# A change to a kernel

A Trainium2 kernel in Tile. Each change is traced through the code before it is run; then its result is given, and at the end why.

## The inputs

From the reference program:

~~~python
kernel_name = 'mk_gnn_resnorm_d1_gnn_r8_220b8f'
_drawn_inputs = setup_inputs
def setup_inputs(seed: int=0):
    np.random.seed(seed)
    _w = jnp.asarray
    def _rec_inputs():
        import jax
        import jax.numpy as jnp
        _gk = jax.random.key(seed)
        x = -0.0005121 + 1.001 * jax.random.normal(jax.random.fold_in(_gk, 1), (6250, 64), jnp.float32)
        _s = jax.random.randint(jax.random.fold_in(_gk, 2), (100000,), 0, 6250, jnp.int32)
        _d = jax.random.randint(jax.random.fold_in(_gk, 3), (100000,), 0, 6250, jnp.int32)
        _loop = jnp.arange(6250, dtype=jnp.int32)
        src = jnp.concatenate([_s, _d, _loop])
        dst = jnp.concatenate([_d, _s, _loop])
        _o = jnp.argsort(dst, stable=True)
        src = src[_o]
        dst = dst[_o]
        edge_attr_64 = -8.16379e-05 + 0.999858 * jax.random.normal(jax.random.fold_in(_gk, 11), (206250, 64), jnp.float32)
        return (x, src, dst, edge_attr_64)
    x, src, dst, edge_attr_64 = _rec_inputs()
    def _L0_gnn_setup():
        import jax, jax.numpy as jnp
        import numpy as np
        N = 6250
        EG = 200000
        IN = 64
        OUT = 64
        H = 4
        D = OUT // H
        key = jax.random.key(seed)
        ks = jax.random.split(key, 12)
        s = 1.0 / np.sqrt(IN)
        return {'x': jax.random.normal(ks[0], (N, IN), jnp.float32), 'edge_attr': jax.random.normal(ks[1], (EG, IN), jnp.float32), 'edge_index': jax.random.randint(ks[2], (2, EG), 0, N, jnp.int32), 'Wq': jax.random.uniform(ks[3], (OUT, IN), jnp.float32, -s, s), 'bq': jax.random.uniform(ks[4], (OUT,), jnp.float32, -s, s), 'Wk': jax.random.uniform(ks[5], (OUT, IN), jnp.float32, -s, s), 'bk': jax.random.uniform(ks[6], (OUT,), jnp.float32, -s, s), 'We': jax.random.uniform(ks[7], (OUT, IN), jnp.float32, -s, s), 'be': jax.random.uniform(ks[8], (OUT,), jnp.float32, -s, s), 'Wv': jax.random.uniform(ks[9], (OUT, IN), jnp.float32, -s, s), 'bv': jax.random.uniform(ks[10], (OUT,), jnp.float32, -s, s)}
    _L0_gnn_all = _L0_gnn_setup()
    _L0_gnn_in = {k: v for k, v in _L0_gnn_all.items() if k in ('Wq', 'bq', 'Wk', 'bk', 'We', 'be', 'Wv', 'bv')}
    del _L0_gnn_all
    return {'x': x, 'src': src, 'dst': dst, 'edge_attr_64': edge_attr_64, 'L0_gnn_Wq': _L0_gnn_in['Wq'], 'L0_gnn_bq': _L0_gnn_in['bq'], 'L0_gnn_Wk': _L0_gnn_in['Wk'], 'L0_gnn_bk': _L0_gnn_in['bk'], 'L0_gnn_We': _L0_gnn_in['We'], 'L0_gnn_be': _L0_gnn_in['be'], 'L0_gnn_Wv': _L0_gnn_in['Wv'], 'L0_gnn_bv': _L0_gnn_in['bv']}
def setup_inputs(seed=0):
    import zlib
    import numpy as np
    out = dict(_drawn_inputs(seed))
    spreads = {}
    factors = {'L0_gnn_bq': 2.919}
    for name, (base, spread) in spreads.items():
        noise = np.random.default_rng([zlib.crc32(name.encode()), seed]).standard_normal(out[name].shape)
        drawn = base * np.exp(spread * noise) if base else spread * noise
        out[name] = jnp.asarray(drawn.astype(out[name].dtype))
    for name, factor in factors.items():
        out[name] = (out[name] * factor).astype(out[name].dtype)
    return out
~~~

## The kernel

This version passes the check below. Parts that the changes do not touch are left out, as marked.

~~~python
from contextlib import ExitStack
import concourse.bass as bass
import concourse.tile as tile
from concourse import mybir
from concourse._compat import with_exitstack
F32 = mybir.dt.float32
BF16 = mybir.dt.bfloat16
I32 = mybir.dt.int32
AF = mybir.ActivationFunctionType
OP = mybir.AluOpType
AX = mybir.AxisListType
P = 128
N = 6250
C = 64
H = 4
D = C // H
E = 206250
T = -(-E // P)
G = 8
NG = -(-T // G)
STEPS = [(g, 2) for g in range(0, NG - 8, 2)] + [(g, 1) for g in range(NG - 8, NG)]
NS = len(STEPS)
NR2 = 112
LG = 2
RG = 16
NB = 50
NR = P * NB
RING = 8
STEP = 31
SLACK = 27
BATCHES = 16, 32, 47
KEYS = 26 * 8
W = 42
CB = 10
KVB = 5
XG = 4
THIRD = 4
TB = 4
PAD = N
SPARE = N + 1
TABLES = 4
BIG = N // P
REST = N - BIG * P
def tiles_of(g):
    return min(G, T - g * G)
def tiles_in(s):
    return sum(tiles_of(g) for g in groups_of(s))
def groups_of(s):
    return range(STEPS[s][0], STEPS[s][0] + STEPS[s][1])
LAST = NS - 8 - 1
PAIRS = [*range(LAST + 1), *range(LAST + 1, NS - 3, 2)]
TARGET = {p: p + (2 if p <= LAST else 3) for p in PAIRS}
def picks_in(p):
    return p in PAIRS
def second_of(s):
    return s if s <= LAST else s - 1 if s - 1 in PAIRS else None
def picks_third(s):
    return picks_in(s) and s % THIRD == 0 and STEPS[TARGET[s]][1] == 2
def is_picked(g, j):
    s = max(s for s in range(NS) if STEPS[s][0] <= g)
    n = tiles_of(g)
    return any(TARGET[p] == s and g == groups_of(s)[-1] and j >= n - 2 - picks_third(p) for p in PAIRS)
ROWED = 6
ROWS = 8
COLUMN = 2 * G - 4
def is_rowed(s):
    return s % ROWED == 0 and 2 * ROWED <= s < NS - 8
def about_where(g):
    return STEP * g + g // 32
def layer_norm(nc, pool, acc, p, b):
    mean = pool.tile([P, b], F32, name="mean")[:p]
    nc.vector.tensor_reduce(mean, acc, axis=AX.X, op=OP.add)
    nc.vector.tensor_scalar(mean, mean, 1.0 / C, None, op0=OP.mult)
    nc.vector.tensor_sub(acc, acc, mean[:, :, None].to_broadcast([p, b, C]))
    sq = pool.tile([P, b, C], F32, name="sq")[:p]
    nc.scalar.activation(sq, acc, AF.Square)
    var = pool.tile([P, b], F32, name="var")[:p]
# ... lines 78 to 83 left out
def tile_gnn(ctx: ExitStack, tc: tile.TileContext, x, xT, wT, bias, beT, weT, eT, src, dst, dst_rows,
             src_rows, out):
    nc = tc.nc
    consts = ctx.enter_context(tc.tile_pool(name="consts", bufs=1))
    dram = ctx.enter_context(tc.tile_pool(name="dram", bufs=1, space=bass.MemoryType.DRAM))
    ctx.enter_context(tc.manual_schedule())
    kv_tab = dram.tile([NR, 2 * C], F32, name="kv_tab")
    q3_tab = dram.tile([NR, 3 * C], BF16, name="q3_tab")
    kv_v = kv_tab.rearrange("(p b) c -> p b c", p=P)
    q3_v = q3_tab.rearrange("(p b) (i c) -> p b i c", p=P, i=3)
    src_i = consts.tile([P, T], I32, name="src_i")
    dst_i = consts.tile([P, T], I32, name="dst_i")
    kvs = [consts.tile([P, 2 * G, 2 * C], F32, name=f"kv{i}") for i in range(KVB)]
    def kv_of(g):
        s = max(s for s in range(NS) if STEPS[s][0] <= g)
        j = (g - STEPS[s][0]) * G
        return kvs[s % KVB][:, j:j + G, :]
    diff = consts.tile([P, P], I32, name="diff")
    nc.gpsimd.iota(diff, pattern=[[1, P]], base=0, channel_multiplier=-1)
    col_i = consts.tile([P, P], I32, name="col_i")
    nc.gpsimd.iota(col_i, pattern=[[1, P]], base=0, channel_multiplier=0)
    row_i = consts.tile([P, 1], I32, name="row_i")
    nc.gpsimd.iota(row_i, pattern=[[0, 1]], base=0, channel_multiplier=1)
    ident = consts.tile([P, P], F32, name="ident")
    ident_b = consts.tile([P, P], BF16, name="ident_b")
    row = consts.tile([P, 1], F32, name="row")
    row3 = consts.tile([P, 1], F32, name="row3")
    row50 = consts.tile([P, P], F32, name="row50")
    block2 = consts.tile([P, NB, 2], BF16, name="block2")
    row_b = consts.tile([P, 1], BF16, name="row_b")
    minus_row3 = consts.tile([P, 1], F32, name="minus_row3")
    one_p = consts.tile([P, 1], F32, name="one_p")
    ones_b = consts.tile([3, P], BF16, name="ones_b")
    key = consts.tile([P, T, 2], BF16, name="key")
    key_i = consts.tile([P, KEYS], I32, name="key_i")
    base = consts.tile([2, NR2], I32, name="base")
    above = consts.tile([P, 7, 32], F32, name="above")
    below = consts.tile([P, 7, 32], F32, name="below")
    key_rows = consts.tile([NR2, 2, G * P], BF16, name="key_rows")
    n_wide = consts.tile([1, 1], I32, name="n_wide")
    we_sb = consts.tile([P, 2 * C], F32, name="we_sb")
    be_p = consts.tile([3, G, C], BF16, name="be_p")
    wkv = consts.tile([P, 2, 2 * C], F32, name="wkv")
    bkv_p = consts.tile([3, G // 2, 2 * C], BF16, name="bkv_p")
    parts = consts.tile([P, NB, 3, C], BF16, name="parts")
    be_all = consts.tile([P, C], F32, name="be_all")
    minus_b = consts.tile([P, P], BF16, name="minus_b")
    acc = consts.tile([P, RING, 4, C], F32, name="acc")
    loads = ctx.enter_context(tc.tile_pool(name="loads", bufs=4))
    windows = ctx.enter_context(tc.tile_pool(name="windows", bufs=8))
    ET, QW, at = {}, {}, {}
    def fetch_edges(q):
        lo, hi = q * LG * G // 2, min((q + 1) * LG * G, T) // 2
        et = loads.tile([P, LG * G // 2, P], F32, name="et")
        nc.sync.dma_start(et[:, :hi - lo, :], eT[:, lo:hi, :])
        for g in range(q * LG, min((q + 1) * LG, NG)):
            ET[g] = et[:, (g % LG) * G // 2:(g % LG + 1) * G // 2, :]
    def fetch_queries(g):
        if g % RG == 0:
            for i in range(2):
                _, vs = nc.values_load_multi_w_load_instructions(
                    base[i:i + 1, g // 2:(g + RG) // 2], engines=[mybir.EngineType.SP], min_val=0,
                    max_val=N, skip_runtime_bounds_check_because="the least of some destinations")
                for k, v in enumerate(vs):
                    at[g + 2 * k + i] = v
        QW[g] = windows.tile([3 * W, C], BF16, name="qw")
        nc.sync.dma_start(QW[g], q3_tab[bass.ds(at[g], W), :].rearrange("n (i c) -> (n i) c", i=3))
    with tc.tile_pool(name="nodes", bufs=1) as nodes, \
            tc.tile_pool(name="chunks", bufs=3) as chunks, \
            tc.tile_pool(name="npsum", bufs=4, space=bass.MemoryType.PSUM) as npsum:
        nc.vector.memset(acc, 0.0)
        about_i = nodes.tile([NG // 2, 2], I32, name="about_i")
        nc.gpsimd.iota(about_i, pattern=[[STEP, 2]], base=0, channel_multiplier=2 * STEP)
        from_i = nodes.tile([P, 7, 32], I32, name="from_i")
        nc.gpsimd.iota(from_i, pattern=[[32 * STEP + 1, 7], [STEP, 32]], base=P - SLACK,
                       channel_multiplier=0)
        block_i = nodes.tile([P, NB, 2], I32, name="block_i")
        nc.gpsimd.iota(block_i, pattern=[[1, NB], [0, 2]], base=0, channel_multiplier=0)
        over_i = nodes.tile([P, 6], I32, name="over_i")
        nc.gpsimd.iota(over_i, pattern=[[-16, 6]], base=-16, channel_multiplier=1)
        three_i = nodes.tile([P, W], I32, name="three_i")
        nc.gpsimd.iota(three_i, pattern=[[-3, W]], base=-3, channel_multiplier=1)
        src_x = nodes.tile([P, XG * G], I32, name="src_x")
        nc.scalar.dma_start(src_x, src[:, :XG * G])
        w_sb = nodes.tile([C + 1, 3 * C], F32, name="w_sb")
        nc.sync.dma_start(w_sb[:C, :], wT)
        nc.sync.dma_start(w_sb[C:C + 1, :], bias)
        xT_sb = nodes.tile([C + 1, NR], F32, name="xT_sb")
        rows_i = nodes.tile([NR2, 2, G * P], I32, name="rows_i")
# ... lines 173 to 181 left out
        bkv = nodes.tile([3, 2 * C], F32, name="bkv")
        nc.sync.dma_start(bkv, bias[:, :2 * C].to_broadcast([3, 2 * C]))
        be_sb = nodes.tile([3, C], F32, name="be_sb")
# ... lines 185 to 189 left out
        XS = [nodes.tile([P, G, C], F32, name=f"xs{g}") for g in range(XG)]
# ... lines 191 to 198 left out
        about = nodes.tile([NG // 2, 2], F32, name="about")
        nc.vector.tensor_copy(about, about_i)
        over = nodes.tile([P, 6], F32, name="over")
        nc.vector.tensor_scalar(over, over_i, -0.5, None, op0=OP.is_gt)
        more32 = nodes.tile([P, 1], F32, name="more32")
        nc.vector.tensor_reduce(more32, over, axis=AX.X, op=OP.add)
        nc.vector.tensor_scalar(about, about, more32[:NG // 2], None, op0=OP.add)
        three = nodes.tile([P, W], F32, name="three")
# ... lines 207 to 216 left out
        def three_parts(out_, values, n, times):
            part = nodes.tile([3, n], BF16, name="part", bufs=2)
            mask = nodes.tile([3, 1], F32, name="mask", bufs=2)
            cut = nodes.tile([3, n], F32, name="cut", bufs=2)
            nc.vector.memset(cut, 0.0)
            for i in range(3):
                nc.vector.tensor_copy(part, values)
                nc.vector.tensor_scalar(mask, row[:3], float(i), None, op0=OP.is_equal)
                nc.vector.scalar_tensor_tensor(cut, part, mask, cut, op0=OP.mult, op1=OP.add)
                if i < 2:
                    nc.vector.tensor_sub(values, values, part)
            nc.vector.tensor_copy(out_, cut[:, None, :].to_broadcast([3, times, n]))
        def weights():
            nc.vector.tensor_scalar(wkv[:, :, :C], wkv[:, :, :C], 1.0 / D ** 0.5, None, op0=OP.mult)
            nc.vector.tensor_scalar(bkv[:, :C], bkv[:, :C], 1.0 / D ** 0.5, None, op0=OP.mult)
            three_parts(bkv_p, bkv, 2 * C, G // 2)
        most = nodes.tile([NR2, 2], F32, name="most")
        least = nodes.tile([NR2, 2], F32, name="least")
        def destinations():
            turned = npsum.tile([2, NR2], F32, name="ps")
# ... lines 237 to 240 left out
            off = nodes.tile([NG // 2, 2], F32, name="off")
# ... lines 242 to 246 left out
            wide = nodes.tile([NR2, 1], F32, name="wide")
            nc.vector.tensor_reduce(wide, most, axis=AX.X, op=OP.add)
            one = nodes.tile([NR2, 1], F32, name="one")
# ... lines 250 to 254 left out
        def masks():
            nc.vector.tensor_scalar(from_i, from_i, P - 1, None, op0=OP.bitwise_and)
            from_f = nodes.tile([P, 7, 32], F32, name="from_f")
            nc.vector.tensor_copy(from_f, from_i)
            nc.vector.tensor_scalar(above, from_f, row, None, op0=OP.is_le)
            nc.vector.tensor_scalar(below, from_f, row, None, op0=OP.is_gt)
        q3 = nodes.tile([P, NB, 3, C], BF16, name="q3")
        for i in range(NB // CB):
            bs = slice(i * CB, (i + 1) * CB)
            kv_sb = chunks.tile([P, CB, 2 * C], F32, name="kv_sb")
            for b in range(0, CB, 2):
                ps = npsum.tile([P, 2, 2 * C], F32, name="ps")
# ... lines 267 to 285 left out
        def rest_of_q():
            q, two = late.pop(0)
            nc.scalar.activation(q3[:, two, 1], q, AF.Copy)
            nc.vector.tensor_sub(q3[:, two, 2], q, q3[:, two, 1])
        for i in range(NB // CB):
            for b in range(0, CB, 2):
                two = slice(i * CB + b, i * CB + b + 2)
                ps = npsum.tile([P, 2, 2 * C], F32, name="ps")
# ... lines 294 to 305 left out
            bs = slice(i * CB, (i + 1) * CB)
            nc.sync.dma_start(q3_v[:, bs], q3[:, bs])
        three_parts(be_p, be_sb, C, G)
        masks()
        pw = npsum.tile([1, 1], F32, name="ps")
# ... lines 311 to 314 left out
        def x_turned(g, h):
            tp = npsum.tile([P, 2, P], F32, name="tp", bufs=2)
            for u in range(2):
                j = 4 * h + 2 * u
                nc.tensor.transpose(tp[:, u, :], XS[g][:, j:j + 2, :].rearrange("p j c -> p (j c)"),
                                    ident)
            xe = nodes.tile([P, 2, P], F32, name="xe", bufs=2)
            nc.scalar.activation(xe, tp, AF.Copy)
            return xe
        def first_kv(g, h, xe):
            pv = npsum.tile([P, 4, 2 * C], F32, name="pv", bufs=2)
            nc.tensor.matmul(pv, ones_b, bkv_p, start=True, stop=False, skip_group_check=True)
            for u in range(2):
                nc.tensor.matmul(pv[:, 2 * u:2 * u + 2, :], xe[:, u, :], wkv, start=False,
                                 stop=u == 1, skip_group_check=True)
            nc.scalar.activation(kv_of(g)[:, 4 * h:4 * h + 4, :], pv, AF.Copy)
        halves = []
        def parts_of_x(b):
            n = min(TB, NB - b)
            px = npsum.tile([P, 2, 2 * C], F32, name="ps").rearrange("p i (j c) -> p (i j) c", j=2)
            px = px[:, :n]
            for u in range(n):
                nc.tensor.transpose(px[:, u, :], xT_sb[:C, (b + u) * P:(b + u + 1) * P],
                                    ident[:C, :C])
            nc.scalar.activation(parts[:, b:b + n, 0], px, AF.Copy)
            nc.vector.tensor_sub(px, px, parts[:, b:b + n, 0])
            halves.append((px, b, n))
        def rest_of_x():
            px, b, n = halves.pop(0)
            nc.scalar.activation(parts[:, b:b + n, 1], px, AF.Copy)
            nc.vector.tensor_sub(parts[:, b:b + n, 2], px, parts[:, b:b + n, 1])
        order = [(g, h) for g in range(XG) for h in range(2)]
        blocks = list(range(0, NB, TB))
        xe = x_turned(*order[0])
        for i, gh in enumerate(order):
            following = x_turned(*order[i + 1]) if i + 1 < len(order) else None
            for b in blocks[2 * i:2 * i + 2]:
                parts_of_x(b)
# ... lines 353 to 356 left out
    def edge_values(pe, et, n, biased=False):
        if not biased:
            nc.tensor.matmul(pe[:, :n, :], ones_b, be_p[:, :n, :], start=True, stop=False,
                             skip_group_check=True)
        for u in range(n // 2):
            nc.tensor.matmul(pe[:, 2 * u:2 * u + 2, :], et[:, u, :], we_sb, start=False,
                             stop=u == n // 2 - 1, skip_group_check=True)
    def keys(t0):
        n = min(KEYS, T - t0)
        nc.vector.tensor_scalar(key_i[:, :n], dst_i[:, t0:t0 + n], P - 1, None, op0=OP.bitwise_and)
        nc.vector.tensor_copy(key[:, t0:t0 + n], key_i[:, :n, None].to_broadcast([P, n, 2]))
    def gather_kv(g, j):
        t = g * G + j
        nc.gpsimd.indirect_dma_start(
            out=kv_of(g)[:, j, :], out_offset=None, in_=kv_tab[:, :],
            in_offset=bass.IndirectOffsetOnAxis(ap=src_i[:, t:t + 1], axis=0))
    for g in range(XG, 2 * KVB - 2):
        for j in range(G):
            if not is_picked(g, j):
                gather_kv(g, j)
    rv = nc.values_load(n_wide[0:1, 0:1], min_val=0, max_val=NR2 * 4)
    with tc.If(rv == 0) as branch:
        with tc.tile_pool(name="work", bufs=2) as work, \
                tc.tile_pool(name="accp", bufs=1) as accp, \
                tc.tile_pool(name="fixed", bufs=1, space=bass.MemoryType.PSUM) as fixed, \
                tc.tile_pool(name="psum", bufs=1, space=bass.MemoryType.PSUM) as psum:
            TO, OH, PE, PQ, M3, PA = ({} for _ in range(6))
            small = fixed.tile([P, 4 * P], F32, name="small")
            col, *from_b = (small[:, i * C:(i + 1) * C].bitcast(BF16) for i in range(4))
            score_all = small[:, 4 * C:4 * C + 2 * G * H]
            pa = small[:, 5 * C:8 * C].rearrange("p (i c) -> p i c", i=3)
            nc.tensor.transpose(col, row_b[:, 0:1].to_broadcast([P, P]), ident_b)
            src_f = accp.tile([P, PAIRS[-1] + 1, 2], F32, name="src_f")
            full = NS - 8 - 2
            for i in range(2):
                t0 = 3 * 2 * G - 2 + i
                nc.vector.tensor_copy(src_f[:, :full, i],
                                      src_i[:, t0:t0 + 2 * G * (full - 1) + 1:2 * G])
            for p in PAIRS[full:]:
                t0 = STEPS[TARGET[p]][0] * G + tiles_in(TARGET[p]) - 2
                nc.vector.tensor_copy(src_f[:, p], src_i[:, t0:t0 + 2])
            thirds = [s for s in range(NS) if picks_third(s)]
            src_f3 = accp.tile([P, len(thirds)], F32, name="src_f3")
            t0 = (thirds[0] + 3) * 2 * G - 3
            nc.vector.tensor_copy(src_f3, src_i[:, t0:t0 + 2 * G * THIRD * (len(thirds) - 1) + 1:
                                                2 * G * THIRD])
            pick = fixed.tile([P, 4 * P], F32, name="pick")
            rows3 = pick[:, :6 * C].rearrange("p (k i c) -> p k i c", k=2, i=3)
            pe_all = fixed.tile([P, 2 * G, C], F32, name="pe")
            HOT, FAR, X, R3 = {}, {}, {}, {}
            def pairs(ap):
                return ap.rearrange("p (a b) -> p a b", b=2)
            def wanted(s, i):
                return picks_third(s) if i == 2 else picks_in(s)
            def sources(s, i):
                if wanted(s, i):
                    FAR[s, i] = work.tile([P, P], BF16, name="far", bufs=3)
                    nc.scalar.activation(FAR[s, i], row50, AF.Identity, scale=-1.0,
                                         bias=src_f3[:, thirds.index(s):][:, :1] if i == 2 else
                                         src_f[:, s, i:i + 1])
            def sources_turned(s, i):
                if wanted(s, i):
                    nc.tensor.transpose(from_b[i], FAR.pop((s, i)), ident_b)
            def blocks(h):
                return slice(h * NB // 2, (h + 1) * NB // 2)
            def hots(s, i, h):
                if wanted(s, i):
                    HOT[s, i, h] = work.tile([P, NB // 2, P], BF16, name="hot", bufs=5)
                    shape = [P, NB // 2, P // 2, 2]
                    nc.vector.tensor_tensor(
                        HOT[s, i, h].rearrange("p b (a c) -> p b a c", c=2),
                        pairs(from_b[i])[:, None].to_broadcast(shape),
                        block2[:, blocks(h), None, :].to_broadcast(shape), op=OP.is_equal)
            def picks(s, i, h):
                if wanted(s, i):
                    hot = HOT.pop((s, i, h))
                    if i == 2 and h == 0:
                        R3[s] = psum.tile([P, G, P], F32, name="pb")
                    to = (rows3[:, i] if i < 2 else
                          R3[s].rearrange("p g e -> p (g e)")[:, :3 * C].rearrange("p (i c) -> p i c", i=3))
                    for k in range(NB // 2):
                        b = h * NB // 2 + k
                        nc.tensor.matmul(to, hot[:, k, :], parts[:, b], start=b == 0,
                                         stop=b == NB - 1)
            def picked_third(s):
                if picks_third(s):
                    to = R3.pop(s).rearrange("p g e -> p (g e)")[:, :3 * C]
                    nc.vector.tensor_reduce(X[s][:, 0], to.rearrange("p (i c) -> p c i", i=3),
                                            axis=AX.X, op=OP.add)
            def picked(s):
                if picks_in(s):
                    X[s] = work.tile([P, 3, C], F32, name="xp")
                    nc.vector.tensor_reduce(X[s][:, 1:], rows3.rearrange("p k i c -> p k c i"),
                                            axis=AX.X, op=OP.add)
            def picked_turned(s):
                if picks_in(s):
                    room = psum.tile([P, G, P], F32, name="pb")
                    xe = work.tile([P, 2, P], F32, name="xe")
                    nc.tensor.transpose(room[:, 0, :], X[s][:, 1:].rearrange("p k c -> p (k c)"), ident)
                    if picks_third(s):
                        nc.tensor.transpose(room[:C, 1, :], X[s][:, 0], ident)
                    nc.scalar.activation(xe[:, 0], room[:, 0, :], AF.Copy)
                    if picks_third(s):
                        nc.scalar.activation(xe[:C, 1], room[:C, 1, :], AF.Copy)
                    X[s] = xe, room[:, 4:7, :]
            def picked_kv(s):
                if picks_in(s):
                    xe, kv = X.pop(s)
                    lo = 0 if picks_third(s) else 1
                    n = tiles_in(TARGET[s])
                    nc.tensor.matmul(kv[:, lo:], ones_b, bkv_p[:, lo:3], start=True, stop=False,
                                     skip_group_check=True)
                    nc.tensor.matmul(kv[:, 1:], xe[:, 0], wkv, start=False, stop=lo == 1,
                                     skip_group_check=True)
                    if lo == 0:
                        nc.tensor.matmul(kv[:, 0], xe[:C, 1], wkv[:C, 0], start=False, stop=True,
                                         skip_group_check=True)
                    nc.scalar.activation(kvs[TARGET[s] % KVB][:, n - 3 + lo:n, :], kv[:, lo:], AF.Copy)
            def gather(s):
                for g in groups_of(s):
                    for j in range(tiles_of(g)):
                        if is_rowed(s) and (g - STEPS[s][0]) * G + j == COLUMN:
                            continue
                        if not is_picked(g, j):
                            gather_kv(g, j)
            RS, RK = {}, {}
            def fetch_rows(s):
                to = -(-(s + 3) // ROWED) * ROWED
                k = s - (to - 2 - ROWED)
                if not is_rowed(to):
                    return
                if k == 0:
                    RS[to] = work.tile([1, P], I32, name="rs")
                    t = STEPS[to][0] * G + COLUMN
                    nc.sync.dma_start(RS[to], src_rows[t:t + 1, :])
                    RK[to] = work.tile([P, 2 * C], F32, name="rk")
                for lo in range(k * P // ROWED // ROWS * ROWS, (k + 1) * P // ROWED // ROWS * ROWS, ROWS):
                    _, vs = nc.values_load_multi_w_load_instructions(
                        RS[to][:, lo:lo + ROWS], engines=[mybir.EngineType.SP], min_val=0, max_val=N,
                        skip_runtime_bounds_check_because="sources are nodes")
                    for i, v in enumerate(vs):
                        nc.sync.dma_start(RK[to][lo + i:lo + i + 1, :], kv_tab[bass.ds(v, 1), :])
            def rows_fetched(s):
                if is_rowed(s):
                    nc.scalar.activation(kvs[s % KVB][:, COLUMN, :], RK.pop(s), AF.Copy)
            def spread(g):
                pb = psum.tile([P, G, P], F32, name="pb")
                for b in range(0, tiles_of(g), 4):
                    nc.tensor.matmul(pb[:, b:b + 4, :],
                                     ident_b[:NR2, g // 2:g // 2 + 1].to_broadcast([NR2, P]),
                                     key_rows[:, g % 2, b * P:(b + 4) * P], start=True, stop=True)
                return pb
            def edges(s, k):
                g = STEPS[s][0] + k
                PE[s] = pe_all
                edge_values(PE[s][:, k * G:(k + 1) * G], ET[g], tiles_of(g), s > 0)
            def biases(s):
                n = tiles_in(s)
                nc.scalar.activation(pe_all[:, :n, :], be_all[:, None, :].to_broadcast([P, n, C]),
                                     AF.Copy)
            def onehot_rows(g, pb):
                n = tiles_of(g)
                TO[g] = work.tile([3 * W, G, P], BF16, name="to", bufs=4)
                nc.scalar.activation(TO[g][:, :n, :], pb[:3 * W, :n, :], AF.Square,
                                     bias=minus_row3[:3 * W])
            def onehot_rows_rest(g):
                n = tiles_of(g)
                nc.scalar.activation(TO[g][:, :n, :], TO[g][:, :n, :], AF.Relu, bias=one_p[:3 * W],
                                     scale=-1.0)
            def onehot_edges(s):
                n, t0 = tiles_in(s), STEPS[s][0] * G
                OH[s] = work.tile([P, 2 * G, P], BF16, name="of")
                shape = [P, n, P // 2, 2]
                nc.vector.tensor_tensor(OH[s].rearrange("p t (a c) -> p t a c", c=2)[:, :n],
                                        pairs(col)[:, None].to_broadcast(shape),
                                        key[:, t0:t0 + n, None, :].to_broadcast(shape),
                                        op=OP.is_equal)
            def queries(s):
                PQ[s] = psum.tile([P, 2 * G, C], F32, name="pq")
                for g in groups_of(s):
                    for j in range(tiles_of(g)):
                        nc.tensor.matmul(PQ[s][:, (g - STEPS[s][0]) * G + j, :], TO[g][:, j, :], QW[g],
                                         start=j == 0, stop=j == tiles_of(g) - 1,
                                         skip_group_check=True)
            def products(s):
                n = tiles_in(s)
                prod = work.tile([P, 2 * G, C], F32, name="prod", bufs=1)
                nc.vector.tensor_mul(prod[:, :n, :], kvs[s % KVB][:, :n, :C], PQ[s][:, :n, :])
                nc.vector.tensor_mul(prod[:, :n, :], prod[:, :n, :], PE[s][:, :n, :])
                return prod
            def scores(s, prod):
                n = tiles_in(s)
                score = score_all[:, :n * H].rearrange("p (g h) -> p g h", h=H)
                nc.vector.tensor_reduce(score, prod[:, :n, :].rearrange("p g (h d) -> p g h d", h=H),
                                        axis=AX.X, op=OP.add)
                nc.vector.tensor_scalar(score, score, -5.0, 5.0, op0=OP.max, op1=OP.min)
                nc.scalar.activation(score, score, AF.Exp)
                return score
            def message(s, score):
                n = tiles_in(s)
                M3[s] = work.tile([P, 2 * G, 3, C], BF16, name="msg3")
                msg = PQ[s]
                nc.vector.tensor_mul(msg[:, :n, :].rearrange("p g (h d) -> p g h d", h=H),
                                     kvs[s % KVB][:, :n, C:].rearrange("p g (h d) -> p g h d", h=H),
                                     score[:, :, :, None].to_broadcast([P, n, H, D]))
                nc.scalar.activation(M3[s][:, :n, 0, :], msg[:, :n, :], AF.Copy)
                return msg
            def minus(s, msg, i):
                n = tiles_in(s)
                for lo in range(0, n, G):
                    hi = min(n, lo + G)
                    nc.tensor.matmul(msg[:, lo:hi, :], minus_b, M3[s][:, lo:hi, i, :], start=False,
                                     stop=True, skip_group_check=True)
                nc.scalar.activation(M3[s][:, :n, i + 1, :], msg[:, :n, :], AF.Copy)
            def sums(s):
                n = tiles_in(s)
                PA[s] = pa
                for j in range(n):
                    nc.tensor.matmul(PA[s], OH[s][:, j, :], M3[s][:, j], start=j == 0, stop=j == n - 1)
            def mask_of(mask, s):
                g = STEPS[s][0]
                return mask[:, g // 32, g % 32:g % 32 + 1]
            def first_row(s):
                return about_where(STEPS[s][0]) - SLACK
            def add(s):
                b = first_row(s) // P
                for k, mask in ((b, above), (b + 1, below)):
                    if 0 <= k < BIG + 1:
                        slot = acc[:, k % RING, :3]
                        nc.vector.scalar_tensor_tensor(slot, PA[s], mask_of(mask, s), slot,
                                                       op0=OP.mult, op1=OP.add)
            B = BIG + 1
            y = accp.tile([P, B, C], F32, name="y")
            stats = accp.tile([P, B, 2], F32, name="stats")
            rstd = accp.tile([P, B], F32, name="rstd")
            due = {b: min([s for s in range(NS) if first_row(s) >= (b + 1) * P] + [NS])
                   for b in range(B)}
            assert due[B - 3] <= NS - 4 and due[B - 2] < NS and first_row(NS - 1) // P == B - 1
            assert BATCHES[-1] == B - 2
            def close(b):
                slot = acc[:, b % RING]
                nc.vector.tensor_reduce(y[:, b, :], slot.rearrange("p i c -> p c i"), axis=AX.X,
                                        op=OP.add)
                if b + RING < B:
                    nc.vector.memset(slot[:, :3], 0.0)
                    n = P if b + RING < BIG else REST
                    nc.sync.dma_start(slot[:n, 3], x[(b + RING) * P:(b + RING) * P + n, :])
            def spreads(b):
                six = work.tile([P, 6], F32, name="six")
                nc.vector.bn_stats(six, y[:, b, :])
                nc.vector.bn_aggr(stats[:, b, :], six)
            def roots(lo, hi):
                nc.vector.tensor_scalar(rstd[:, lo:hi], stats[:, lo:hi, 1], 1e-5, None, op0=OP.add)
                nc.scalar.activation(rstd[:, lo:hi], rstd[:, lo:hi], AF.Sqrt)
            def scales(lo, hi):
                nc.vector.reciprocal(rstd[:, lo:hi], rstd[:, lo:hi])
            def norm(b):
                nc.vector.tensor_scalar(y[:, b, :], y[:, b, :], stats[:, b, 0:1], rstd[:, b:b + 1],
                                        op0=OP.subtract, op1=OP.mult)
                n = P if b < BIG else REST
                nc.sync.dma_start(out[b * P:b * P + n, :], y[:n, b, :])
            def last_add(s):
                t = work.tile([P, C], F32, name="t")
                nc.vector.tensor_reduce(t, PA[s].rearrange("p i c -> p c i"), axis=AX.X, op=OP.add)
                nc.vector.scalar_tensor_tensor(y[:, B - 1, :], t, mask_of(above, s), y[:, B - 1, :],
                                               op0=OP.mult, op1=OP.add)
            closed, scaled, normed = 0, 0, 0
            sources(0, 0)
            sources_turned(0, 0)
            keys(0)
            for k, g in enumerate(groups_of(0)):
                onehot_rows(g, spread(g))
                onehot_rows_rest(g)
                edges(0, k)
            queries(0)
            onehot_edges(0)
            sources(0, 1)
            sources(1, 0)
            sources(0, 2)
            for h in range(2):
                hots(0, 0, h)
            for s in range(NS):
                more = s + 1 < NS
                for g in groups_of(s):
                    if g % LG == 0 and g + 2 * LG < NG:
                        fetch_edges(g // LG + 2)
                if s + 2 < NS:
                    for g in groups_of(s + 2):
                        fetch_queries(g)
                fetch_rows(s)
                nexts = list(groups_of(s + 1)) if more else []
                if s:
                    sums(s - 1)
                sources_turned(second_of(s), 1)
                sources_turned(s + 1, 0)
                sources_turned(s, 2)
                prod = products(s)
                picked(second_of(s - 1))
                picked_third(s - 1)
                if more:
                    onehot_rows(nexts[0], spread(nexts[0]))
                picks(s, 0, 0)
                score = scores(s, prod)
                if more:
                    biases(s + 1)
                    onehot_rows_rest(nexts[0])
                if s:
                    add(s - 1)
                msg = message(s, score)
                if s + KVB - 1 < NS:
                    gather(s + KVB - 1)
                if nexts[1:]:
                    onehot_rows(nexts[1], spread(nexts[1]))
                for k in range(len(nexts)):
                    edges(s + 1, k)
                minus(s, msg, 0)
                picked_turned(second_of(s - 1))
                if nexts[1:]:
                    onehot_rows_rest(nexts[1])
                hots(second_of(s), 1, 0)
                picks(s, 0, 1)
                minus(s, msg, 1)
                picked_kv(second_of(s - 1))
                if not more:
                    close(B - 2)
                    spreads(B - 2)
                hots(second_of(s), 1, 1)
                picks(second_of(s), 1, 0)
                sources(second_of(s + 1), 1)
                sources(s + 2, 0)
                sources(s + 1, 2)
                if more:
                    rows_fetched(s + 1)
                    if nexts[0] * G % KEYS == 0:
                        keys(nexts[0] * G)
                    onehot_edges(s + 1)
                    queries(s + 1)
                picks(second_of(s), 1, 1)
                for h in range(2):
                    hots(s, 2, h)
                for h in range(2):
                    picks(s, 2, h)
                for h in range(2):
                    hots(s + 1, 0, h)
                if more:
                    while closed < B - 2 and due[closed] <= s:
                        close(closed)
                        spreads(closed)
                        closed += 1
                    if closed in BATCHES and closed > scaled:
                        roots(scaled, closed)
                        scales(scaled, closed)
# ... lines 709 to 713 left out
            assert normed == B - 2
            sums(NS - 1)
            roots(B - 2, B - 1)
            close(B - 1)
            last_add(NS - 1)
            spreads(B - 1)
            roots(B - 1, B)
# ... lines 721 to 724 left out
    with branch.Else():
        sums = [dram.tile([NR, C], F32, name=f"sums{i}") for i in range(TABLES)]
        with tc.tile_pool(name="gconsts", bufs=1) as gc, \
                tc.tile_pool(name="gloads", bufs=3) as loads, \
                tc.tile_pool(name="ggath", bufs=3) as gath, \
                tc.tile_pool(name="gwork", bufs=2) as work, \
                tc.tile_pool(name="gpsum", bufs=2, space=bass.MemoryType.PSUM) as psum:
            zeros = gc.tile([P, NB * C], F32, name="zeros")
# ... lines 733 to 735 left out
            q_tab = dram.tile([NR, C], F32, name="q_tab")
            q_sb = gc.tile([P, NB, C], F32, name="q_sb")
            parts = gc.tile([P, NB, 3, C], BF16, name="parts")
            nc.sync.dma_start(parts, q3_v)
            nc.vector.tensor_add(q_sb, parts[:, :, 1], parts[:, :, 2])
            nc.vector.tensor_add(q_sb, q_sb, parts[:, :, 0])
            nc.sync.dma_start(q_tab.rearrange("(p b) c -> p b c", p=P), q_sb)
            upto = gc.tile([P, P], F32, name="upto")
            nc.vector.tensor_scalar(upto, diff, 0.0, None, op0=OP.is_le)
            spare = gc.tile([P, 1], F32, name="spare")
            nc.vector.tensor_scalar(spare, row, float(SPARE), None, op0=OP.add)
            dst_f = gc.tile([P, T], F32, name="dst_f")
            nc.vector.tensor_copy(dst_f, dst_i)
            dst_s = gc.tile([P, T], F32, name="dst_s")
            nc.vector.tensor_scalar(dst_s, dst_f, spare, None, op0=OP.subtract)
            ET, Q, AGG, IDX = {}, {}, {}, {}
            def load(g):
                n = tiles_of(g) // 2
                ET[g] = loads.tile([P, G // 2, P], F32, name="get")
                nc.sync.dma_start(ET[g][:, :n, :], eT[:, g * G // 2:g * G // 2 + n, :])
            def gather(g, j):
                if j == 0:
                    Q[g] = gath.tile([P, G, C], F32, name="gq")
                t = g * G + j
                if g >= 2 * KVB - 2 or is_picked(g, j):
                    gather_kv(g, j)
                nc.gpsimd.indirect_dma_start(
                    out=Q[g][:, j, :], out_offset=None, in_=q_tab[:, :],
                    in_offset=bass.IndirectOffsetOnAxis(ap=dst_i[:, t:t + 1], axis=0))
            def scatter(g, j):
                nc.gpsimd.indirect_dma_start(
                    out=sums[(g * G + j) % TABLES][:, :],
                    out_offset=bass.IndirectOffsetOnAxis(ap=IDX[g][:, j:j + 1], axis=0),
                    in_=AGG[g][:, j, :], in_offset=None, compute_op=OP.add)
            def compute(g):
                n = tiles_of(g)
                t0 = g * G
                same = work.tile([P, G, P], F32, name="same")
                count = work.tile([P, G], F32, name="count")
                for b in range(n // 4):
                    pb = psum.tile([P, 4, P], F32, name="gpb")
# ... lines 777 to 784 left out
                rows = work.tile([P, G], F32, name="rows")
                nc.vector.scalar_tensor_tensor(rows[:, :n], count[:, :n], 1.0, dst_s[:, t0:t0 + n],
                                               op0=OP.is_equal, op1=OP.mult)
                IDX[g] = work.tile([P, G], I32, name="idx", bufs=3)
                nc.vector.tensor_scalar(IDX[g][:, :n], rows[:, :n], spare, None, op0=OP.add)
                pe = psum.tile([P, G, C], F32, name="gpe")
                edge_values(pe, ET[g], n)
                prod = work.tile([P, G, C], F32, name="gprod")
                nc.vector.tensor_mul(prod[:, :n, :], kv_of(g)[:, :n, :C], Q[g][:, :n, :])
                nc.vector.tensor_mul(prod[:, :n, :], prod[:, :n, :], pe[:, :n, :])
                score = work.tile([P, G, H], F32, name="gscore")
# ... lines 796 to 801 left out
                AGG[g] = work.tile([P, G, C], F32, name="agg", bufs=2)
                msg = work.tile([P, G, C], F32, name="gmsg")
# ... lines 804 to 806 left out
                pa = psum.tile([P, G, C], F32, name="gpa")
# ... lines 808 to 824 left out
        with tc.tile_pool(name="last", bufs=1) as last:
            B = BIG + 1
            def both(move, side, ap):
                move(side[:, :BIG, :], ap[:P * BIG, :].rearrange("(p n) c -> p n c", p=P))
                move(side[:REST, BIG, :], ap[P * BIG:N, :])
            acc = last.tile([P, B, C], F32, name="gacc")
            nc.vector.memset(acc[:, BIG, :], 0.0)
            both(nc.sync.dma_start, acc, x)
            for i, s in enumerate(sums):
                part = last.tile([P, B, C], F32, name="part", bufs=2)
# ... lines 835 to 840 left out
def kernel(x, src, dst, edge_attr_64, L0_gnn_Wq, L0_gnn_bq, L0_gnn_Wk, L0_gnn_bk,
# ... lines 842 to 845 left out
    def padded(a, n, value=0):
        a = np.asarray(a)
        return np.concatenate([a, np.full((n - a.shape[0], *a.shape[1:]), value, a.dtype)])
    def whole(a):
        return np.ascontiguousarray(np.asarray(a))
# ... lines 851 to 866 left out
    args = [nc.dram_tensor(n, a.shape, mybir.dt.from_np(a.dtype), kind="ExternalInput").ap()
            for n, a in arrays.items()]
    args.append(nc.dram_tensor("out", (N, C), F32, kind="ExternalOutput").ap())
# ... lines 870 to 873 left out
~~~

## The check

Each version is built for the chip and then run in the instruction-level simulator with its race detector on. The run must end, and the outputs must be finite and agree with the reference within bounds. A version can fail by a data race, a semaphore race, a deadlock, NaN or inf, wrong values, a read of memory that it has not written, or a refusal by the build. The simulator fills memory that was never written with NaN and refuses most reads of bytes that still belong to an earlier tile. Tile gives a tile its slot at its first write; tiles of one tag take their slots in the order in which the code first writes them, while other ready work may be reordered; a deadlock over slots is found when the kernel is built.

## Change 1, to the kernel above

~~~diff
--- before.py
+++ after.py
@@ -34,7 +34,7 @@
 CB = 10
 KVB = 5
 XG = 4
-THIRD = 4
+THIRD = 5
 TB = 4
 PAD = N
 SPARE = N + 1
@@ -48,21 +48,20 @@
 def groups_of(s):
     return range(STEPS[s][0], STEPS[s][0] + STEPS[s][1])
 LAST = NS - 8 - 1
-PAIRS = [*range(LAST + 1), *range(LAST + 1, NS - 3, 2)]
-TARGET = {p: p + (2 if p <= LAST else 3) for p in PAIRS}
-def picks_in(p):
-    return p in PAIRS
-def second_of(s):
-    return s if s <= LAST else s - 1 if s - 1 in PAIRS else None
+def is_rowed2(s):
+    return s % ROWED2 == OFF and ROWED2 < s < NS - 8
+def picks_in(s):
+    return 0 <= s <= LAST
 def picks_third(s):
-    return picks_in(s) and s % THIRD == 0 and STEPS[TARGET[s]][1] == 2
+    return picks_in(s) and s % THIRD == 0 and STEPS[s + 2][1] == 2
 def is_picked(g, j):
     s = max(s for s in range(NS) if STEPS[s][0] <= g)
-    n = tiles_of(g)
-    return any(TARGET[p] == s and g == groups_of(s)[-1] and j >= n - 2 - picks_third(p) for p in PAIRS)
+    return picks_in(s - 2) and g == groups_of(s)[-1] and j >= G - 2 - picks_third(s - 2)
 ROWED = 6
 ROWS = 8
 COLUMN = 2 * G - 4
+ROWED2, OFF = 16, 4
+COLUMN2 = 2 * G - 5
 def is_rowed(s):
     return s % ROWED == 0 and 2 * ROWED <= s < NS - 8
 def about_where(g):
@@ -386,15 +385,15 @@
             score_all = small[:, 4 * C:4 * C + 2 * G * H]
             pa = small[:, 5 * C:8 * C].rearrange("p (i c) -> p i c", i=3)
             nc.tensor.transpose(col, row_b[:, 0:1].to_broadcast([P, P]), ident_b)
-            src_f = accp.tile([P, PAIRS[-1] + 1, 2], F32, name="src_f")
+            src_f = accp.tile([P, LAST + 1, 2], F32, name="src_f")
             full = NS - 8 - 2
             for i in range(2):
                 t0 = 3 * 2 * G - 2 + i
                 nc.vector.tensor_copy(src_f[:, :full, i],
                                       src_i[:, t0:t0 + 2 * G * (full - 1) + 1:2 * G])
-            for p in PAIRS[full:]:
-                t0 = STEPS[TARGET[p]][0] * G + tiles_in(TARGET[p]) - 2
-                nc.vector.tensor_copy(src_f[:, p], src_i[:, t0:t0 + 2])
+            for s in range(full, LAST + 1):
+                t0 = STEPS[s + 2][0] * G + G - 2
+                nc.vector.tensor_copy(src_f[:, s], src_i[:, t0:t0 + 2])
             thirds = [s for s in range(NS) if picks_third(s)]
             src_f3 = accp.tile([P, len(thirds)], F32, name="src_f3")
             t0 = (thirds[0] + 3) * 2 * G - 3
@@ -463,7 +462,7 @@
                 if picks_in(s):
                     xe, kv = X.pop(s)
                     lo = 0 if picks_third(s) else 1
-                    n = tiles_in(TARGET[s])
+                    n = tiles_in(s + 2)
                     nc.tensor.matmul(kv[:, lo:], ones_b, bkv_p[:, lo:3], start=True, stop=False,
                                      skip_group_check=True)
                     nc.tensor.matmul(kv[:, 1:], xe[:, 0], wkv, start=False, stop=lo == 1,
@@ -471,11 +470,12 @@
                     if lo == 0:
                         nc.tensor.matmul(kv[:, 0], xe[:C, 1], wkv[:C, 0], start=False, stop=True,
                                          skip_group_check=True)
-                    nc.scalar.activation(kvs[TARGET[s] % KVB][:, n - 3 + lo:n, :], kv[:, lo:], AF.Copy)
+                    nc.scalar.activation(kvs[(s + 2) % KVB][:, n - 3 + lo:n, :], kv[:, lo:], AF.Copy)
             def gather(s):
                 for g in groups_of(s):
                     for j in range(tiles_of(g)):
-                        if is_rowed(s) and (g - STEPS[s][0]) * G + j == COLUMN:
+                        column = (g - STEPS[s][0]) * G + j
+                        if is_rowed(s) and column == COLUMN or is_rowed2(s) and column == COLUMN2:
                             continue
                         if not is_picked(g, j):
                             gather_kv(g, j)
@@ -496,9 +496,27 @@
                         skip_runtime_bounds_check_because="sources are nodes")
                     for i, v in enumerate(vs):
                         nc.sync.dma_start(RK[to][lo + i:lo + i + 1, :], kv_tab[bass.ds(v, 1), :])
+            def fetch_rows2(s):
+                to = (s + 2 - OFF) // ROWED2 * ROWED2 + ROWED2 + OFF
+                k = s - (to - 2 - ROWED2)
+                if not is_rowed2(to):
+                    return
+                if k == 0:
+                    RS[to, 2] = work.tile([1, P], I32, name="rs2")
+                    t = STEPS[to][0] * G + COLUMN2
+                    nc.sync.dma_start(RS[to, 2], src_rows[t:t + 1, :])
+                    RK[to, 2] = work.tile([P, 2 * C], F32, name="rk2")
+                lo = k * ROWS
+                _, vs = nc.values_load_multi_w_load_instructions(
+                    RS[to, 2][:, lo:lo + ROWS], engines=[mybir.EngineType.Activation], min_val=0,
+                    max_val=N, skip_runtime_bounds_check_because="sources are nodes")
+                for i, v in enumerate(vs):
+                    nc.scalar.dma_start(RK[to, 2][lo + i:lo + i + 1, :], kv_tab[bass.ds(v, 1), :])
             def rows_fetched(s):
                 if is_rowed(s):
                     nc.scalar.activation(kvs[s % KVB][:, COLUMN, :], RK.pop(s), AF.Copy)
+                if is_rowed2(s):
+                    nc.scalar.activation(kvs[s % KVB][:, COLUMN2, :], RK.pop((s, 2)), AF.Copy)
             def spread(g):
                 pb = psum.tile([P, G, P], F32, name="pb")
                 for b in range(0, tiles_of(g), 4):
@@ -647,11 +665,11 @@
                 nexts = list(groups_of(s + 1)) if more else []
                 if s:
                     sums(s - 1)
-                sources_turned(second_of(s), 1)
+                sources_turned(s, 1)
                 sources_turned(s + 1, 0)
                 sources_turned(s, 2)
                 prod = products(s)
-                picked(second_of(s - 1))
+                picked(s - 1)
                 picked_third(s - 1)
                 if more:
                     onehot_rows(nexts[0], spread(nexts[0]))
@@ -670,28 +688,30 @@
                 for k in range(len(nexts)):
                     edges(s + 1, k)
                 minus(s, msg, 0)
-                picked_turned(second_of(s - 1))
                 if nexts[1:]:
                     onehot_rows_rest(nexts[1])
-                hots(second_of(s), 1, 0)
+                hots(s, 1, 0)
                 picks(s, 0, 1)
+                picked_turned(s - 1)
                 minus(s, msg, 1)
-                picked_kv(second_of(s - 1))
                 if not more:
                     close(B - 2)
                     spreads(B - 2)
-                hots(second_of(s), 1, 1)
-                picks(second_of(s), 1, 0)
-                sources(second_of(s + 1), 1)
+                hots(s, 1, 1)
+                picks(s, 1, 0)
+                picked_kv(s - 1)
+                sources(s + 1, 1)
                 sources(s + 2, 0)
                 sources(s + 1, 2)
                 if more:
                     rows_fetched(s + 1)
+                fetch_rows2(s)
+                if more:
                     if nexts[0] * G % KEYS == 0:
                         keys(nexts[0] * G)
                     onehot_edges(s + 1)
                     queries(s + 1)
-                picks(second_of(s), 1, 1)
+                picks(s, 1, 1)
                 for h in range(2):
                     hots(s, 2, h)
                 for h in range(2):
~~~

### Trace

1. Hunks in order, without judgement.
 - `THIRD` goes from 4 to 5.
 - `PAIRS`, `TARGET` and `second_of` go. `picks_in(s)` becomes `0 <= s <= LAST`, the target is `s + 2`, and `is_rowed2`, `ROWED2, OFF = 16, 4` and `COLUMN2 = 11` arrive.
 - `src_f` becomes `[P, LAST + 1, 2]` with a new tail loop.
 - `picked_kv` writes `kvs[(s + 2) % KVB]`.
 - `gather` skips column 11 on `is_rowed2` steps.
 - `fetch_rows2` adds tags `rs2` and `rk2` (pool `work`, 2 bufs), ACT register loads and ACT-issued DMAs.
 - `rows_fetched` copies `RK.pop((s, 2))` into column 11.
 - In the main loop `second_of(s)` becomes `s`; `picked_turned(s - 1)` moves behind `picks(s, 0, 1)`, and `picked_kv(s - 1)` behind `picks(s, 1, 0)`; `fetch_rows2(s)` follows `rows_fetched`.

2. Constants. T = 1612, NG = 202, STEPS has 97 double steps (0..96) and 8 single ones (97..104), so NS = 105 and LAST = 96. The last group has 4 tiles. Old PAIRS ended 97, 99, 101; those picks now disappear.

3. Does some column of the late steps go unwritten? `is_picked` for step s needs `picks_in(s - 2)`, so s runs 2..98. Step 97 (group 194) and step 98 have 8 tiles, with j >= 6 picked. Steps 99..104 are picked nowhere, and `gather(s)` fetches all their tiles. `picked_kv(96)` runs at s = 97 with n = 8, lo = 1, and writes columns 6:8 of `kvs[98 % 5]`, read by `products(98)`. Every column has one writer.

4. Are negative or overlarge arguments safe? `picked(-1)` at s = 0 and `is_picked` at s = 0, 1 hit `picks_in` false; `picks_third` short-circuits on it, so `STEPS[s + 2]` is indexed at most at 98. `is_rowed2` names globals defined later, but is only called afterwards. Every printed use of `second_of`, `TARGET` and `PAIRS` is replaced.

5. `src_f` values. full = 95. For s = 0, t0 = 46, which is step 2's first tile 32 plus 14. For s = 94, column 46 + 94*16 = 1550, equal to step 96's 1536 + 14. For s = 95, 194*8 + 6 = 1558; for s = 96, 1566. The largest index read is 96, within 97 entries.

6. `src_f3`. Thirds need s % 5 == 0 and s + 2 <= 96: 0, 5, ..., 90, which is 19 entries. t0 = 3*16 - 3 = 45, step 80. Entry 1 is 125; step 7 begins at tile 112, plus 13 = 125. The last is 45 + 1440 = 1485; step 92 begins at 1472, plus 13 = 1485. These match `is_picked`'s j >= 5 in the second group, local column 13.

7. `fetch_rows2` by hand. s = 0: to = -16 + 20 = 4, `is_rowed2(4)` false, return. s = 2: to = 20, k = 0, so `RS[20, 2]` and `RK[20, 2]` are created and rows 0..7 fetched. s = 10: k = 8, rows 64..71. s = 17: k = 15, rows 120..127. s = 18: to = 36, k = 0. The last served is to = 84 over s = 66..81; from s = 82 to = 100, refused by `s < NS - 8`. All 128 rows are written for 20, 36, 52, 68 and 84.

8. Is the read side matched? `rows_fetched(20)` runs at s = 19, after s = 17, and pops `(20, 2)`. `gather(20)`, at s = 16, skips local column 11 under the same predicate. Steps 36 and 84 are also `is_rowed`; keys `36` and `(36, 2)` differ and columns 12 and 11 differ. The tile is t = 40*8 + 11 = 331 for step 20, taken from `src_rows` as the old column is; how `src_rows` is filled lies in omitted lines of `kernel`, but it already serves column 12 and is laid out by tile.

9. Slots of `rs2` and `rk2`. `RK[20, 2]` lives to s = 19 and the next is first written at s = 18; two buffers hold both. The third is first written at s = 34, long after the first's last read. No wait points forward in program order.

10. ACT's new neighbours. At k = 0 SP issues the `RS` load, then ACT loads eight registers from it. Could that close a cycle? The SP load comes earlier in the manual order, and its slot's last reader is an earlier ACT load, so all waits point backward. The DMAs use registers loaded on Activation and are issued by `nc.scalar`, the same engine. The Trainium skill names SP and ACT as the HWDGE issuers; no third issuer appears. Values are at most 6250 and `kv_tab` has 6400 rows. Each DMA moves one 512-byte row on one partition, with the copy ordered behind them by tracked dependencies on `RK`.

11. Ring reuse in `kvs`. At s = 19 the ACT copy writes `kvs[20 % 5]` column 11; its previous user was step 15, finished four steps earlier. `gather(s + 4)` at step s takes step s - 1's slot, while `picked_kv(s - 1)` writes slot (s + 1) % 5, a different one.

12. The moved pair and tag `pb` (one buffer, two banks). `picked_turned(s - 1)` first writes `room`, held until `picked_kv(s - 1)`. Between them stand `minus(s, msg, 1)`, perhaps `close(B - 2)`, `hots(s, 1, 1)` and `picks(s, 1, 0)`. Does any first-write a `pb`? Only `spread`, `picks` with i == 2, and `picked_turned` do. The second `spread` comes before, and `picks(s, 2, 0)` after. `R3[s]` is last read by `picked_third(s)` in step s + 1, ahead of `spread(nexts[0])`. No slot deadlock.

13. PSUM bits. In `room`, transposes write tiles 0 and 1 (first bank) and `kv` is tiles 4..6 (second bank), so the `start=True` bias matmul clears only its own group. In `pick`, the order per step is (0,0), (0,1), (1,0), (1,1): group i = 0 ends at b = 49 before group i = 1 starts. The skill's PSUM page says a start clears bits, not data, so `rows3[:, 0]` survives. `picked(s - 1)` reads both halves before `picks(s, 0, 0)` restarts; both were written for every s in 0..96. The interposed `minus` and `picks` touch `pq` and `pick`, other banks than `pb`.

14. `far` and `hot`. Creation of `far` is (s+1,1), (s+2,0), (s+1,2), consumed next step in that order, three buffers. `hot` peaks at three or four live tiles of five. After s = 96 none is made or popped: `sources(97, 1)` and `hots(97, 0, h)` are refused by `wanted`, as are their consumers.

15. Else branch. It gathers g >= 8 and picked tiles of g < 8; the prologue gathers the rest of groups 4..7 under the same `is_picked`. Steps 2 and 3 give consistent answers, and `is_rowed2` is false there.

16. Space, bytes per partition. Consts: 3*6448 + 40960 + 19200 + 8192 + 4096 and small items make about 102020. `loads` 16384, `windows` 1024. `work`: hot 32000, msg3 12288, to 8192, of 8192, prod 4096, xe 2048, xp 1536, far 768, rs/rk 2048, rs2/rk2 2048, rest 576, total 73792. `accp` about 14004. The sum is about 207224 in the If arm, against about 208 KiB, leaving that arm some 5.6 KiB. PSUM stays at 1 + 1 + 2 + 2 + 2 = 8 banks.

17. Weighing. No step leads to a fault. The riskiest new access is the ACT copy of `RK[(s, 2)]` into column 11; it closes with `lo = k * ROWS` over k = 0..15, ending two steps before `rows_fetched(s + 1)`. Residual risk is the SBUF margin and ACT-side dynamic DMAs. The forecast is that the version passes.

Verdict before the run: it passes the check (chance of passing: 92 in 100).

### Result

The version passed the check. It also gave the right result on a Trainium2 chip.

## Why change 1 passed

A near version deadlocked:

~~~text
DeadlockException: Deadlock detected!
Tile pb_7619 (needed by I-7620, InstMatmult from kernel.py::523) is waiting for a slot of tag 'pb' (without tag= or offset=, a tile's tag is its name) of pool 'psum' (bufs=1); all of that tag's slots are held by pb_7537.
Tile rk2_7384 (needed by I-7402, InstDMACopy from kernel.py::514) is waiting for a slot of tag 'rk2' (without tag= or offset=, a tile's tag is its name) of pool 'work' (bufs=1); all of that tag's slots are held by rk2_1783.
If the tiles on a line above must be live at the same time, raise bufs= for their tag or give some of them another tag.
  line 890, in kernel: with tile.TileContext(nc) as tc:
~~~

From that version to this one:

~~~diff
--- before.py
+++ after.py
@@ -503,8 +503,8 @@
                     return
                 if k == 0:
-                    RS[to, 2] = work.tile([1, P], I32, name="rs2", bufs=1)
+                    RS[to, 2] = work.tile([1, P], I32, name="rs2")
                     t = STEPS[to][0] * G + COLUMN2
                     nc.sync.dma_start(RS[to, 2], src_rows[t:t + 1, :])
-                    RK[to, 2] = work.tile([P, 2 * C], F32, name="rk2", bufs=1)
+                    RK[to, 2] = work.tile([P, 2 * C], F32, name="rk2")
                 lo = k * ROWS
                 _, vs = nc.values_load_multi_w_load_instructions(
~~~

The easiest place to break was the lifetime of the new row tiles. `fetch_rows2(18)` gives `to = 36`, `k = 0`, and its first `nc.scalar.dma_start` writes `RK[36, 2]`. `RK[20, 2]` is still live then: its reader, `nc.scalar.activation(kvs[s % KVB][:, COLUMN2, :], RK.pop((s, 2)), AF.Copy)`, is issued at s = 19 by `rows_fetched(s + 1)`. Both instructions are ACT's, under `manual_schedule()`, so the earlier DMA cannot be passed by the later copy. `name="rk2"` without `bufs=` takes the pool's two buffers, so both tiles fit. The third tile comes at s = 34, after the first was freed at s = 19.

The near version wrote `name="rk2", bufs=1`. Its message says rk2_7384, needed by the DMA I-7402, waits for the only slot, held by rk2_1783. These are likely `RK[36, 2]` and `RK[20, 2]`, the first overlap. The pb line is likely a consequence: a reader of pb_7537 behind the blocked ACT DMA. The message does not name that reader. Whether `bufs=1` on `rs2` alone would also fail is not run.

The deciding rule comes from the message and the code's order: a tile's first write needs a free slot, and the read that frees it must not be queued behind that write.

The trace in hindsight. The forecast was right. Step 9 decided it: two `rk2` buffers cover s = 18 to s = 19, which is exactly what the near version lacked. Step 17 named the ACT copy of `RK[(s, 2)]` as the riskiest new access, but cleared it only by the fetch count `lo = k * ROWS` and did not mention that overlap.

Step 14 is false at "`hot` peaks at three or four live tiles of five": counted in program order, at most two are live, for example (s, 0, 1) and (s, 1, 0) before `picks(s, 0, 1)`. The margin is larger, so nothing changes.

Step 8 rested on the left-out filling of `src_rows`. The pass settles that doubt, the space margin and the ACT-issued dynamic DMAs; the chip result also covers the last.

To carry over. When a prefetch spread over several steps gets its own tag, find the step where the next tile is first written and the step where the current one is last read. If the write comes first in one engine's order, and `manual_schedule()` fixes that order, one buffer deadlocks: raising the tag's `bufs=` to two, giving one of the tiles another tag, or moving the read ahead of the write cures it.
